# A change to a kernel

A Trainium2 kernel in raw Bass. Each change is traced through the code before it is run; then its result is given, and at the end why.

## The inputs

The reference program's inputs, by name, type and shape:

~~~text
L0_attn_u: float32 [8, 512, 128]
L0_attn_dt: float32 [64]
L0_attn_A: float32 [64]
L0_attn_Bmat: float32 [128, 64]
L0_attn_C: float32 [64, 128]
L0_attn_D: float32 [128]
L0_attn_norm_w: float32 [128]
L0_ffn_w_red: float32 [128, 16]
L0_ffn_wg: float32 [8, 16]
L0_ffn_W1: float32 [8, 128, 256]
L0_ffn_b1: float32 [8, 256]
L0_ffn_W2: float32 [8, 256, 128]
L0_ffn_b2: float32 [8, 128]
L0_c: float32 [8, 128]
L0_wmod: float32 [128, 768]
L1_attn_Wq: float32 [1024, 128]
L1_attn_Wk: float32 [1024, 128]
L1_attn_Wv: float32 [1024, 128]
L1_attn_Wlr: float32 [32, 128]
L1_attn_Wbeta: float32 [32, 128]
L1_attn_Wo: float32 [128, 1024]
L1_attn_W_in_init: float32 [1, 64, 16, 64]
L1_attn_W_out_init: float32 [1, 64, 16, 64]
L1_ffn_Wg: float32 [128, 8]
L1_ffn_W1: float32 [8, 128, 512]
L1_ffn_b1: float32 [8, 512]
L1_ffn_W2: float32 [8, 512, 128]
L1_ffn_b2: float32 [8, 128]
L1_c: float32 [8, 128]
L1_wmod: float32 [128, 768]
~~~

## The kernel

This version passes the check below. Parts that the changes do not touch are left out, as marked.

~~~python
from contextlib import ExitStack
import concourse.bass as bass
from concourse import mybir
ALU = mybir.AluOpType
ACT = mybir.ActivationFunctionType
AX_X = mybir.AxisListType.X
F32 = mybir.dt.float32
BF16 = mybir.dt.bfloat16
I32 = mybir.dt.int32
ds = bass.ds
P = 128
B, L, C = 8, 512, 128
BP = B // 2
# ... lines 14 to 27 left out
TILES0 = T + E
GRP = 4
# ... lines 30 to 34 left out
SA, CA, GA, SB, CB, GB = range(6)
# ... lines 36 to 38 left out
    def link(self, ins):
        ins.then_inc(self.sem, 1)
        self.k += 1
        self.eng.wait_ge(self.sem, self.base + self.k)
# ... lines 43 to 52 left out
def program(nc, A):
    ctx = ExitStack()
    with ctx:
# ... lines 56 to 60 left out
        mod = [sb(f"mod{l}", [P, BP * 6 * C]) for l in range(2)]
        ident = sb("ident", [P, P])
# ... lines 63 to 68 left out
        before, before_own, all_ones, own_ones, first_half = (masks[:, n * P:(n + 1) * P] for n in range(5))
        pair_no = sb("pair_no", [P, 2 * T], BF16)
        iota_b = sb("iota_b", [P, 8 * P], BF16)
        rows_b = sb("rows_b", [P, 2 * T], BF16)
        consts = sb("consts", [P, 128])
        iota_t, first_w, edges, tile_no = (consts[:, a:b] for a, b in ((0, 40), (40, 48), (56, 88), (88, 120)))
        part_no, batch_bit = consts[:, 120:121], consts[:, 121:122]
        arena = sb("arena", [P, 31744])
        def view(at, n, dt=F32):
            v = arena[:, at:at + n]
            return v if dt is F32 else v.bitcast(dt)
        sums, var, rstd = small[:, 0:T], small[:, 32:32 + T], small[:, 64:64 + T]
        ln_eps, rms_eps = small[:, 96:97], small[:, 97:98]
        dt2, a2, dts, decay = (small[:, 98 + n:99 + n] for n in range(4))
        dt_terms = small[:, 102:106]
        mod_cols = [small[:, 448 + 32 * l:480 + 32 * l] for l in range(2)]
        psum = ctx.enter_context(nc.psum_tensor("psum", [P, 4096], F32))
        ps = [psum[:, 1024 * i:1024 * (i + 1)] for i in (0, 2, 1, 3)]
        xn = [[view(2048 * k + 1024 * u, W8) for u in range(2)] for k in range(2)]
        h_rows = [view(4096 + 1024 * u, W8) for u in range(2)]
        sq = view(6144, W8)
        rms, ups = ([view(7168 + 1024 * k + L * u, L) for u in range(2)] for k in range(2))
        stats = view(9216, 6 * T)
        xs = [view(9472 + 1024 * u, W8) for u in range(2)]
        a_bc = view(11520, L)
        spread = view(12032, 3 * T)
        states = [view(19712 + L * u, L) for u in range(2)]
        nb, bmat, normw = view(20736, S), view(20800, S), view(20864, 1)
        cmat, d_bc = view(20880, C), view(23024, C)
        c_gated, d_gated = ([view(21008 + 512 * k + C * bp, C) for bp in range(BP)] for k in range(2))
        gate_sign, gate_size = (view(22032 + 496 * n, 496) for n in range(2))
        ct, cth = view(23408, 16), view(23424, 16)
        st = [view(28672 + 512 * l, 512) for l in range(2)]
        wm = [view(29696 + 768 * l, 768) for l in range(2)]
        w1a, w2a, b2a = view(12288, E * F0), view(14336, E * F0), view(18432, E * C)
        w1x = [view(16384 + 1024 * u, GRP * F0) for u in range(2)]
        logits, shifted, e_exp, pick, onehot, cum, rank = (view(19456 + 256 * n, T * E) for n in range(7))
        onehot_b = view(21504, T * E // 2, BF16)
        n_cmp = view(21632, 320)
        tile_hot = view(21952, T * 40 // 2, BF16)
        tile_b, tile_nb = view(22592, T // 2, BF16), view(22608, T // 2, BF16)
# ... lines 110 to 117 stand in the diff
        mx, m2, slot_f, tile_f, row_f, score, e_sum, n_tiles, t_end, t_start = (route[:, 32 * n:32 * n + 32] for n in range(10))
        wk, pos, e_of, keep = (route[:, 320 + 64 * n:384 + 64 * n] for n in range(4))
        id_f = route[:, 576:656]
        ids_i = route[:, 656:696].bitcast(I32)
        t_exp_i = route[:, 696:736].bitcast(I32)
        slot_i = route[:, 736:800].bitcast(I32)
        tile_i = route[:, 800:832].bitcast(I32)
        t_exp_f = route[:, 864:904]
        b1c = route[:, 848:864]
        wg1 = route[:, 992:1000]
        w1s = view(24064, E * F1)
        w2s = view(19840, E * F1)
        b1t, b2b = view(14336, E * 4), view(14400, E * C)
        pick1, sh1, pr1, sh2 = view(15488, 256), view(15744, 256), view(16000, 256), view(17536, 256)
        oh1, up_to = view(16256, 256, BF16), view(16512, 256, BF16)
        numbers, rhs1 = view(17024, 512, BF16), view(18752, 1024, BF16)
        rk1, scr1, cap1 = view(17792, 256), view(18048, 512), view(16768, E)
        first, second = view(16784, 32, BF16), view(16816, 32, BF16)
        pos_hot = view(0, T * P, BF16)
        gx1, o1_st = ([view(2048 * k + 256 * e, 2 * C) for e in range(E)] for k in range(2))
        xg1 = view(5120, 2 * C)
        hg1 = [view(5632 + 1024 * u, 4 * 2 * C) for u in range(2)]
        back1 = view(0, 2 * BP * W8)
        weights = [view(at, W8) for at in (8192, 9216, 10240, 11264, 12288, 13312, 28160, 29184)]
        h_dram = [nc.dram_tensor(f"h_rows{f}", (B * L, C), F32, kind="Internal").ap() for f in range(2)]
        o_dram = nc.dram_tensor("o_rows", (TILES0 * P, C), F32, kind="Internal").ap()
        y_dram = nc.dram_tensor("y_rows", (P + 2 * B * L, C), F32, kind="Internal").ap()
        group_stats, group_mv, group_rstd, group_bias = (small[:, a:b] for a, b in ((0, 24), (24, 32), (32, 36), (36, 40)))
        n2_stats, n2_mv, n2_rstd, n2_bias = ([route[:, 904 + 40 * u + a:904 + 40 * u + b] for u in range(2)]
                                             for a, b in ((0, 24), (24, 32), (32, 36), (36, 40)))
        hq = view(6144, T * P)
        qk = [view(2048 * u, 2048) for u in range(2)]
        th = [view(4096 + 1024 * u, 1024) for u in range(2)]
        vT = [view(6144 + 1024 * u, 1024) for u in range(2)]
        v_tok = [view(8192 + 1024 * u, 1024) for u in range(2)]
        p_tok, k_tok, g_tok = view(10240, 1024), view(11264, 1024), view(12288, 1024)
        oT, w_outT = view(13312, 1024), view(14336, 1024)
        last_oT = oT, w_outT
        zs_at, eye_at = 15360, 23488
        zs = [view(zs_at + 2048 * u, 2048) for u in range(2)]
        wd, lr = view(19456, 1024), view(20480, 1024)
# ... lines 159 to 177 left out
        mod_mm, mod_out, cols_set = sem("mod_mm"), sem("mod_out"), sem("cols_set")
# ... lines 179 to 206 left out
        gathered = [sem(f"gathered{u}") for u in range(2)]
        x_turned, xg_ready, h_mm, hb_ready, hg_ready, w1_chosen, o_mm, o_ready = (
            sem("ex_" + n) for n in ("x_turned", "xg_ready", "h_mm", "hb_ready", "hg_ready", "w1_chosen", "o_mm", "o_ready"))
# ... lines 210 to 218 left out
        def tiles(ap, i, n=NC):
            return ap[:, ds(i * (n * C), n * C)].rearrange("p (t c) -> p t c", c=C)
        def mod_of(l, bp, j):
            return mod[l][:, ds(bp * (6 * C) + j * C, C)]
# ... lines 223 to 227 left out
        def after(eng, sem, n):
            if n > 0:
                eng.wait_ge(sem, n)
# ... lines 231 to 247 left out
        def group_tiles(c):
            x3 = x_sb[:, :].rearrange("p (b t c) -> p b t c", b=BP, t=NC)[:, :, c, :]
            return back[c % 2].rearrange("p (b c) -> p b c", c=C), x3, mod[0][:, :].rearrange("p (b j c) -> p b j c", j=6, c=C)[:, :, GB, :]
        def second_rows(c):
            rows = hT[:, 0:T * P].rearrange("p (b t c) -> p b t c", b=BP, t=NC)[:, :, c, :]
            m = mod[1][:, :].rearrange("p (b j c) -> p b j c", j=6, c=C)
# ... lines 254 to 256 left out
        def apart(eng):
            eng.sem_inc(passed, 1)
        def experts_of(eng, g):
            four = eng.value_load(t_exp_i[0:1, ds(g, 1)], min_val=0, max_val=E ** GRP - 1)
            return [((four >> (3 * t)) & (E - 1)).with_bounds(min_val=0, max_val=E - 1) for t in range(GRP)]
        @block.sync
        def _(sp):
# ... lines 264 to 319 left out
            for bp in range(BP):
                sp.wait_ge(fr_rows, bp + 1)
                sp.dma_start(h_dram[0][bp * NC * P:(bp + 1) * NC * P, :].rearrange("(t p) c -> p t c", p=P),
# ... lines 323 to 331 left out
            with sp.Fori(0, TILES0 // GRP // 2) as i:
                for u in range(2):
                    g = i * 2 + u
                    sp.wait_ge(o_ready, g * GRP + GRP + 1)
                    sp.dma_start(o_dram[ds(g * (GRP * P), GRP * P), :].rearrange("(t p) c -> p t c", p=P),
                                 o_st[u].rearrange("p (t c) -> p t c", c=C)).then_inc(o_stored[u], 16)
            for u in range(2):
                sp.wait_ge(o_stored[u], 16 * (TILES0 // GRP // 2) + 16)
# ... lines 340 to 346 left out
            def store_rows(c):
                sp.wait_ge(h_ready, c + 1)
                sp.dma_start(h_dram[1].rearrange("(b t p) c -> p b t c", b=BP, p=P)[:, :, c, :], second_rows(c)[0]).then_inc(h_stored[0], 16)
# ... lines 350 to 373 left out
        def _(pool):
            chain = Chain(pool, pool_step)
            chain.link(pool.memset(ident[:, :], 0.0))
# ... lines 377 to 380 left out
            chain.link(pool.affine_select(out=ident[:, :], in_=ident[:, :], compare_op=ALU.not_equal, fill=1.0, base=0,
# ... lines 382 to 384 left out
            chain.link(pool.affine_select(out=masks[:, 0:2 * P].rearrange("q (k p) -> q k p", k=2), in_=masks[:, 0:2 * P].rearrange("q (k p) -> q k p", k=2),
                               compare_op=ALU.is_gt, fill=0.0, base=0, pattern=[[0, 2], [1, P]], channel_multiplier=-1))
            chain.link(pool.memset(before_own[0:CH, CH:P], 0.0))
            chain.link(pool.memset(own_ones[0:CH, CH:P], 0.0))
            chain.link(pool.memset(own_ones[CH:P, 0:CH], 0.0))
            chain.link(pool.memset(first_half[CH:P, :], 0.0))
            chain.link(pool.memset(first_half[0:CH, 0:CH], 0.0))
            imprecise = dict(allow_small_or_imprecise_dtypes=True)
            chain.link(pool.iota(iota_b[:, :], pattern=[[1, P], [0, 8]], base=0, channel_multiplier=0, **imprecise))
            chain.link(pool.iota(iota_t, pattern=[[1, 40]], base=0, channel_multiplier=0, **imprecise))
            chain.link(pool.iota(first_w, pattern=[[-1, E]], base=E, channel_multiplier=0, **imprecise))
            chain.link(pool.iota(edges, pattern=[[P, T]], base=0, channel_multiplier=0, **imprecise))
            chain.link(pool.iota(pair_no[:, :], pattern=[[T, 2], [1, NC], [NC, BP]], base=P, channel_multiplier=0, **imprecise))
            chain.link(pool.iota(tile_no, pattern=[[1, T]], base=0, channel_multiplier=0, **imprecise))
            chain.link(pool.iota(part_no, pattern=[[0, 1]], base=0, channel_multiplier=1, **imprecise))
            chain.link(pool.memset(batch_bit[0:CH], 0.0))
            chain.link(pool.memset(batch_bit[CH:P], 1.0))
            pool.sem_inc(consts_made, 1)
            for u in range(2):
                chain.link(pool.memset(xs[u], 0.0))
                pool.sem_inc(o_stored[u], 16)
            pool.sem_inc(consts_made, 1)
            for k, bp in FRONT_NORMS:
                pool.wait_ge(fr_rates[k], bp + 1)
                after(pool, fr_turned[k], bp - 1)
                for t in range(ACT_TILES, NC):
                    n = bp * NC + t
                    last = pool.tensor_scalar(xn[k][bp % 2][:, t * C:(t + 1) * C], x_sb[:, n * C:(n + 1) * C],
                                              rstd[:, n:n + 1], sums[:, n:n + 1], ALU.mult, ALU.add)
                last.then_inc(fr_normed_too[k], 1)
            finish(pool, 1)
            def rows_of(table, n):
                return bass.IndirectOffsetOnAxis(ap=table[:, n:n + 1], axis=0)
            def gather_back(n):
                c, bp = divmod(n, BP)
                after(pool, group_taken, c - 1)
                apart(pool)
                pool.indirect_dma_start(back[c % 2][:, bp * C:(bp + 1) * C], None, o_dram[:, :], rows_of(slot_i, bp * NC + c),
                                        bounds_check=TILES0 * P - 1, oob_is_err=False).then_inc(back_in[c % 2], 16)
            pool.wait_ge(tokens_set, BP + 1)
            for u in range(2):
# ... lines 426 to 435 stand in the diff
                gather_back(n)
            pool.wait_ge(w_set, 16 * 80)
            def decay(w, k, t, done):
                w4 = w[t % BP].rearrange("r (b p c) -> r b p c", b=2, c=D)
                d4 = wd[:, tile_of(t) * 32:tile_of(t) * 32 + 32].rearrange("r (b k p) -> r k b p", b=2, k=2)[:, k]
                pool.tensor_tensor(w4, w4, d4.unsqueeze(3).to_broadcast([P, 2, HP, D]), ALU.mult).then_inc(done, 1)
            def decay_out(t):
                pool.wait_ge(pe_ow, t + 1)
                after(pool, wout_new, t - 3)
                decay(w_out, 1, t, wout_dec)
            def decay_in(t):
                pool.wait_ge(pe_z, 2 * t + 2)
                after(pool, win_new, t - 3)
                decay(w_in, 0, t, win_dec)
            def rate(x, k, t, done):
                x3 = x.rearrange("r (h d) -> r h d", d=D)
                pool.tensor_tensor(x3, x3, lr[:, tile_of(t) * 32 + k * H:tile_of(t) * 32 + k * H + H].unsqueeze(2).to_broadcast([P, H, D]),
                                   ALU.mult).then_inc(done, 1)
            def scale_v(t):
                pool.wait_ge(vtok_out, t + 1)
                pool.wait_ge(group_rates, t // BP + 1)
                rate(v_tok[t % 2], 1, t, v_scaled)
            def scale_k(t):
                pool.wait_ge(ktok_out, t + 1)
                pool.wait_ge(group_rates, t // BP + 1)
                rate(k_tok, 0, t, k_scaled)
            def normalise_p(t, k, done):
                pool.wait_ge(z_summed, t + 1 + (k if t == TZ - 1 else 0))
                if t >= TU:
                    z3 = zs[t % 2][:, k * 1024:(k + 1) * 1024].rearrange("r (h n) -> r h n", n=CH)
                    pool.tensor_tensor(z3, z3, z_rec[t % 2][:, 16 * k:16 * k + 16].unsqueeze(2).to_broadcast([P, 16, CH]), ALU.mult).then_inc(done, 1)
                    return
                z4 = zs[t % 2].rearrange("r (s k b n) -> r s k b n", s=8, k=2, b=2)[:, :, k]
                r3 = z_rec[t % 2].rearrange("r (s k b) -> r s k b", s=8, k=2)[:, :, k]
                pool.tensor_tensor(z4, z4, r3.unsqueeze(3).to_broadcast([P, 8, 2, CH]), ALU.mult).then_inc(done, 1)
            def make_g(t):
                pool.wait_ge(am_done, t + 1)
                pool.tensor_tensor(g_tok, g_tok, p_tok, ALU.mult).then_inc(g_done, 1)
            def add_y(t):
                pool.wait_ge(y_scaled, t + 1)
                x = x_sb[:, tile_of(t) * C:(tile_of(t) + 1) * C]
# ... lines 477 to 543 left out
            def fetch_rows(e):
                apart(pool)
                for t in range(2):
                    pool.indirect_dma_start(gx1[e][:, t * C:(t + 1) * C], None, h_dram[1][:, :], rows_of(ids_i, e + E * t),
                                            bounds_check=B * L - 1, oob_is_err=False).then_inc(slots_in[e % AHEAD], 16)
            def scatter_rows(e):
                pool.wait_ge(o_ready, TILES0 + 1 + e + 1)
                apart(pool)
                for t in range(2):
                    pool.indirect_dma_start(y_dram[:, :], rows_of(ids_i, e + (2 * E + E * t)), o1_st[e][:, t * C:(t + 1) * C], None,
# ... lines 554 to 563 left out
        def _(act):
# ... lines 565 to 583 left out
            def columns_out(l):
                act.wait_ge(mod_mm, 1 + (2 * BP + 1) * l)
                act.activation(mod_cols[l], ps[1][:, 0:32], ACT.Copy).then_inc(mod_out, 1)
            def modulation_out(l, bp):
                act.wait_ge(mod_mm, 2 + BP * l + bp)
                act.activation(mod[l][:, bp * 6 * C:(bp + 1) * 6 * C], ps[(2 if l == 0 else 0) + bp % 2][:, 0:6 * C], ACT.Copy
                               ).then_inc(mod_out, 1)
# ... lines 591 to 680 left out
            def bring_experts(g, u):
                of = experts_of(act, g)
                for t, e in enumerate(of):
                    last = act.activation(w1x[u][:, t * F0:(t + 1) * F0], w1a[:, ds(e * F0, F0)], ACT.Copy)
                last.then_inc(w1_chosen, 1)
            def gelu(g, u):
                act.wait_ge(hb_ready, g * GRP + GRP)
# ... lines 688 to 692 left out
            with act.Fori(0, TILES0 // GRP // 2 - 1) as i:
# ... lines 694 to 696 left out
            for u in range(2):
                gelu(TILES0 // GRP - 2 + u, u)
# ... lines 699 to 872 left out
            def make_weights(n):
                k, bp = divmod(n, BP)
                for t in range(NC):
                    at = k * T + t * BP + bp
                    last = act.activation(weights[n][:, t * P:(t + 1) * P], ident[:, :], ACT.Copy, scale=wk[:, at:at + 1])
# ... lines 878 to 881 left out
            g0 = TILES0 // GRP
            act.wait_ge(f1_b, 64)
            for e in range(E):
                act.wait_ge(h_mm, e + (TILES0 + 1))
# ... lines 886 to 891 left out
        def _(dve):
# ... lines 893 to 915 left out
            def hold_gate(l, j):
                g = mod[l][:, :].rearrange("p (b j c) -> p b j c", j=6, c=C)[:, :, j, :]
                for half in (slice(0, 2), slice(2, 4)):
                    h = g[:, half]
                    t3, t4 = (x[:, 0:2 * C].rearrange("p (b c) -> p b c", c=C) for x in (gate_sign, gate_size))
                    chain.link(dve.tensor_scalar(t3, h, 0.0, 2.0, ALU.is_ge, ALU.mult))
                    chain.link(dve.scalar_tensor_tensor(t4, h, -1.0, h, ALU.mult, ALU.max))
                    chain.link(dve.tensor_scalar(t4, t4, 0.25, None, ALU.max))
                    chain.link(dve.scalar_tensor_tensor(h, t3, -1.0, t4, ALU.add, ALU.mult))
# ... lines 925 to 957 left out
            dve.wait_ge(mod_out, 1)
# ... lines 959 to 967 left out
            dve.wait_ge(mod_out, 1 + BP)
            hold_gate(0, GA)
            for bp in range(BP):
                last = dve.tensor_tensor(c_gated[bp], cmat, mod_of(0, bp, GA), ALU.mult)
                chain.link(dve.tensor_tensor(d_gated[bp], d_bc, mod_of(0, bp, GA), ALU.mult))
            dve.sem_inc(a0_gates, 1)
# ... lines 974 to 1009 left out
            hold_gate(0, GB)
# ... lines 1011 to 1056 left out
            slot_tiles = iota_b[:, 0:320].rearrange("p (s t) -> p s t", t=8).unsqueeze(1).to_broadcast([P, T // 8, 40, 8])
            chain.link(dve.tensor_tensor(t4(tile_hot), slot_tiles, over_s(tile_b), ALU.is_equal))
            dve.tensor_tensor(t4(t_rhs[:, 0:T * 40]), t4(tile_hot), over_s(tile_nb), ALU.mult)
            dve.tensor_scalar(t_rhs[:, T * 40:T * 80], tile_hot, part_no, None, ALU.mult).then_inc(rhs_ready, 1)
            for i in range(T // 8):
                slots_hot(r_hot, i)
            dve.wait_ge(ids_mm, 1)
            chain.link(dve.tensor_copy(id_f, ps[2][:, 0:80]))
            chain.link(dve.scalar_tensor_tensor(id_f[:, 0:40], id_f[:, 0:40], float(P), id_f[:, 40:80], ALU.mult, ALU.add))
            dve.tensor_copy(ids_i, id_f[:, 0:40]).then_inc(tokens_set, 1)
            c3 = n_cmp.rearrange("p (t e) -> p t e", e=E)
            chain.link(dve.tensor_tensor(c3, iota_t.unsqueeze(2).to_broadcast([P, 40, E]), over_t(t_end[:, 0:E], 40), ALU.is_ge))
            chain.link(dve.tensor_reduce(t_exp_f, c3, AX_X, ALU.add))
            chain.link(dve.tensor_scalar(t_exp_f, t_exp_f, float(E - 1), None, ALU.min))
            g4 = t_exp_f.rearrange("p (g t) -> p t g", t=GRP)
            packed = g4[:, GRP - 1, :]
            for t in range(GRP - 2, -1, -1):
                chain.link(dve.scalar_tensor_tensor(packed, packed, float(E), g4[:, t, :], ALU.mult, ALU.add))
            dve.tensor_copy(t_exp_i[:, 0:TILES0 // GRP], packed).then_inc(experts_set, 1)
            dve.wait_ge(ex_done, 1)
            chain.link(dve.tensor_reduce(e_sum, te(e_exp), AX_X, ALU.add))
            chain.link(dve.reciprocal(score, e_sum))
            dve.tensor_copy(own_f, own_ones)
            dve.wait_ge(mod_out, 2 * BP + 2)
            plus = mod_cols[1].rearrange("c (k s b) -> c k s b", k=2, s=2)[:, :, 0, :]
            dve.tensor_scalar(plus, plus, 1.0, None, ALU.add).then_inc(own_set, 1)
            m = mod[1][:, :].rearrange("p (b j c) -> p b j c", j=6, c=C)
            chain.link(dve.tensor_scalar(m[:, :, CB, :], m[:, :, CB, :], 1.0, None, ALU.add))
            dve.wait_ge(f0_w, 64)
            dve.wait_ge(experts_set, BP + 1)
            def add_bias1(g, u):
                of = experts_of(dve, g)
                for t, e in enumerate(of):
                    dve.wait_ge(h_mm, g * GRP + (t // 2 * 2 + 2))
                    of_tile = lambda ap: ap[:, t * F0:(t + 1) * F0].rearrange("p (j s) -> p j s", j=2)
                    dve.tensor_tensor(of_tile(hb[u]), of_tile(ps[1 + u]), b1c[:, ds(e * 2, 2)].unsqueeze(2).to_broadcast([P, 2, P]),
                                      ALU.add).then_inc(hb_ready, 1)
            def add_bias2(g, u, n):
                of = experts_of(dve, g)
                dve.wait_ge(o_stored[u], n * 16 + 16)
                dve.wait_ge(o_mm, g * GRP + GRP)
# ... lines 1098 to 1117 stand in the diff
            add_bias2(last, 1, last // 2)
# ... lines 1119 to 1124 stand in the diff
                dve.wait_ge(back_in[c % 2], c // 2 * 64 + 64)
                chain.link(dve.tensor_tensor(b3, b3, of_tiles, ALU.mult))
                chain.link(dve.tensor_tensor(b3, b3, gates, ALU.mult))
                dve.tensor_tensor(x3, x3, b3, ALU.add).then_inc(group_taken, 1)
            def group_measure(c):
                dve.wait_ge(group_taken, c + 1)
                for bp in range(BP):
                    t = bp * NC + c
                    last = dve.bn_stats(group_stats[:, bp * 6:(bp + 1) * 6], x_sb[:, t * C:(t + 1) * C])
                last.then_inc(group_measured, 1)
                dve.wait_ge(group_measured, c + 1)
                for bp in range(BP):
                    last = dve.bn_aggr(group_mv[:, 2 * bp:2 * bp + 2], group_stats[:, bp * 6:(bp + 1) * 6])
                last.then_inc(group_var, 1)
            def group_rate(c):
                dve.wait_ge(group_std, c + 1)
                chain.link(dve.reciprocal(group_rstd, group_rstd))
                mv = group_mv.rearrange("p (b k) -> p b k", k=2)
                dve.scalar_tensor_tensor(group_bias, mv[:, :, 0], -1.0, group_rstd, ALU.mult, ALU.mult).then_inc(group_rated, 1)
            def group_rates_out(c):
                dve.wait_ge(group_summed, c + 1)
                sums_of = ps[1 if c else 0]
                dve.tensor_scalar(wd.rearrange("r (b t g) -> r b t g", b=BP, t=NC)[:, :, c, :],
                                  sums_of[:, 768:896].rearrange("r (b g) -> r b g", b=BP), BASE_WD * 0.5 / CH, BASE_WD * 0.5, ALU.mult, ALU.add)
                for k in range(2):
                    f = BASE_LR * (0.25, 0.5)[k]
                    last = dve.tensor_scalar(lr.rearrange("r (b t k h) -> r b t k h", b=BP, t=NC, k=2)[:, :, c, k, :],
                                             sums_of[:, 512:640].rearrange("r (b k h) -> r b k h", b=BP, k=2)[:, :, k, :],
                                             f / CH, f, ALU.mult, ALU.add)
                last.then_inc(group_rates, 1)
            def second_out(c):
                dve.wait_ge(n2_turned, BP + c + 1)
                dve.tensor_copy(hq[:, c * 512:(c + 1) * 512], ps[3][:, c % 2 * 512:c % 2 * 512 + 512]).then_inc(n2_back, 1)
            def second_stats(c, bp):
                t = bp * NC + c
                dve.wait_ge(x_added, 4 * c + bp + 1)
                return dve.bn_stats(n2_stats[c % 2][:, bp * 6:(bp + 1) * 6], x_sb[:, t * C:(t + 1) * C])
            def second_moments(c):
                dve.wait_ge(n2_measured, BP + c + 1)
                for bp in range(BP):
                    last = dve.bn_aggr(n2_mv[c % 2][:, 2 * bp:2 * bp + 2], n2_stats[c % 2][:, bp * 6:(bp + 1) * 6])
# ... lines 1166 to 1230 left out
            def gate_y(t):
                dve.wait_ge(pe_y, t + 1)
                after(dve, x_added, t)
                dve.tensor_tensor(y_gated, y_bank(t), mod_of(1, t % BP, GA), ALU.mult).then_inc(y_scaled, 1)
# ... lines 1235 to 1347 left out
            et = lambda ap: ap.rearrange("p (e t) -> p e t", t=2 * T)
            by_e = oh1.rearrange("p (t e) -> p e t", e=E)
            dve.tensor_tensor(et(numbers[:, 0:512]), by_e, over_e2(pair_no[:, :], E), ALU.mult)
            chain.link(dve.tensor_scalar(et(numbers[:, 512:1024]), by_e, part_no, None, ALU.mult))
            dve.wait_ge(ex_done, 2)
            chain.link(dve.tensor_reduce(e_sum, te(pr1), AX_X, ALU.add))
            chain.link(dve.scalar_tensor_tensor(row_f, e_sum, 1e-9, tile_f, ALU.mult, ALU.add))
            chain.link(dve.tensor_scalar(row_f, row_f, 1.0, None, ALU.add))
            chain.link(dve.reciprocal(wk[:, 0:T], row_f))
            dve.tensor_tensor(wk[:, T:2 * T], wk[:, 0:T], tile_f, ALU.mult).then_inc(wk_set, 1)
            dve.wait_ge(cnt_done, 2)
            ranks, total = ps[2][:, 0:512], ps[2][:, 512:512 + E]
            half = T * E
            dve.tensor_tensor(scr1[:, 0:half], ranks[:, 0:half], oh1[:, 0:half], ALU.mult)
            chain.link(dve.tensor_scalar(cap1, total, float(CAP), None, ALU.min))
            chain.link(dve.tensor_tensor(te(rk1), te(ranks[:, half:2 * half]), over_t(cap1), ALU.add))
            chain.link(dve.tensor_tensor(scr1[:, half:2 * half], rk1, oh1[:, half:2 * half], ALU.mult))
            chain.link(dve.tensor_reduce(pos, te(scr1), AX_X, ALU.add))
            beyond = keep
            dve.tensor_scalar(first, pos, float(P), None, ALU.is_lt)
            chain.link(dve.tensor_scalar(beyond, pos, float(P), None, ALU.is_ge))
            dve.scalar_tensor_tensor(rows_b[:, :], beyond, -float(P), pos, ALU.mult, ALU.add)
            chain.link(dve.scalar_tensor_tensor(second, pos, float(CAP), beyond, ALU.is_lt, ALU.mult))
            r4 = rhs1.rearrange("p (j r t) -> p j r t", j=2, t=2 * T)
            for j, tile in enumerate((first, second)):
                last = dve.tensor_tensor(r4[:, j], numbers.rearrange("p (r t) -> p r t", t=2 * T), over_e2(tile, 2 * E), ALU.mult)
            last.then_inc(rhs_ready, 1)
            for n in range(2 * T // 8):
                slots_hot(pos_hot, n)
            dve.wait_ge(ids_mm, 2)
            id3 = id_f[:, 0:32].rearrange("p (j m) -> p j m", j=2)
            found = ps[0][:, 0:32].rearrange("p (j m) -> p j m", j=2)
            pair3, in3 = id3[:, :, 0:E], id3[:, :, E:2 * E]
            off3, row3 = (id_f[:, 32 + 16 * n:48 + 16 * n].rearrange("p (j e) -> p j e", j=2) for n in range(2))
            chain.link(dve.tensor_copy(id3, found))
            dve.tensor_scalar(off3, pair3, float(P + T), -float(B * L), ALU.is_ge, ALU.mult)
            chain.link(dve.scalar_tensor_tensor(row3, pair3, float(P), in3, ALU.mult, ALU.add))
            chain.link(dve.scalar_tensor_tensor(row3, row3, -float(P * P), off3, ALU.add, ALU.add))
            dve.tensor_scalar(ids_i[:, 0:2 * E].rearrange("p (j e) -> p j e", j=2), row3, 0.0, None, ALU.max).then_inc(ids_set, 1)
            dve.wait_ge(ids_set, BP + 1)
            chain.link(dve.scalar_tensor_tensor(row3, in3, float(2 * T), pair3, ALU.mult, ALU.add))
# ... lines 1389 to 1395 stand in the diff
                dve.wait_ge(o_mm, e + (TILES0 + 1))
                dve.tensor_tensor(o1_st[e].rearrange("p (t c) -> p t c", c=C),
                                  ps[3][:, u * 512:u * 512 + 2 * C].rearrange("p (t c) -> p t c", c=C),
                                  over_tiles(b2b[:, e * C:(e + 1) * C], 2), ALU.add).then_inc(o_ready, 1)
            dve.wait_ge(f1_b, 64)
            slot_rows_out(0)
            for e in range(1, E):
                slot_rows_out(e)
                if e >= 2:
                    results_out(e - 2)
            results_out(E - 2)
            results_out(E - 1)
            for n in range(2 * BP):
                bp, h = n // 2, n % 2
                y3 = tiles(back1, 4 * bp + h, 4)
                dve.wait_ge(y_sum, n + 1)
                chain.link(dve.tensor_tensor(y3, ps[bp][:, h * 512:(h + 1) * 512].rearrange("p (t c) -> p t c", c=C),
                                             over_tiles(mod[1][:, (bp * 6 + GB) * C:(bp * 6 + GB + 1) * C], 4), ALU.mult))
                dve.tensor_tensor(tiles(x_sb, n, 4), tiles(x_sb, n, 4), y3, ALU.add).then_inc(x_final, 1)
            finish(dve, 3)
        @block.tensor
        def _(pe):
            def keep_warm(n, out):
                for _ in range(n):
                    pe.matmul(out, ident[:, :], ident[:, :], start=True, stop=True)
            def rows_half(r):
                return slice(r * CH, r * CH + CH)
            def columns(l):
                pe.wait_ge(wm_in[l], 16)
                pe.wait_ge(cond_spread, l + 1)
                for k, j in enumerate((CA, SA, CB, SB)):
                    mm = pe.matmul(ps[1][:, k * B:(k + 1) * B], wm[l][:, j * C:(j + 1) * C],
                                   st[l].rearrange("k (b n) -> k b n", n=CH)[:, :, 0], start=True, stop=True)
                mm.then_inc(mod_mm, 1)
            def modulation(l, bp):
                out = ps[(2 if l == 0 else 0) + bp % 2]
                for a, b in ((0, 512), (512, 768)):
                    mm = pe.matmul(out[:, a:b], st[l][:, bp * P:(bp + 1) * P], wm[l][:, a:b], start=True, stop=True)
                mm.then_inc(mod_mm, 1)
            def turn_rows(k, bp, out):
                pe.wait_ge(fr_normed[k], bp + 1)
                pe.wait_ge(fr_normed_too[k], bp + 1)
                for t in range(NC):
                    for be in range(2):
                        mm = pe.transpose(out[:, be * L + t * CH:be * L + (t + 1) * CH], xn[k][bp % 2][rows_half(be), t * C:(t + 1) * C],
                                          ident[rows_half(be), rows_half(be)])
# ... lines 1442 to 1457 left out
            def back_and_gate(bp):
                pe.wait_ge(fr_hT[1], bp + 1)
                for t in range(NC):
                    at = (bp * NC + t) * P
                    for r in range(2):
                        mm = pe.transpose(ps[1][:, r * L + t * CH:r * L + (t + 1) * CH], hT[rows_half(r), at:at + P],
                                          ident[rows_half(r), rows_half(r)])
# ... lines 1465 to 1473 left out
            for bp in range(2, BP):
                pe.wait_ge(mod_out, bp)
                modulation(0, bp)
            pe.wait_ge(mod_out, 1)
            turn_rows(0, 1, ps[1])
            pe.wait_ge(mod_out, 1 + BP)
            pe.wait_ge(a0_gates, 1)
            up_and_squares(0)
            pe.wait_ge(a0_sq, 1)
            turn_rows(0, 2, ps[0])
            pe.wait_ge(gw, 35)
            pe.transpose(ps[3][0:16, 0:E], wg_n[0:E, :], ident[0:E, 0:E]).then_inc(gw, 1)
            pe.wait_ge(gw, 37)
            pe.matmul(ps[3][:, 512:512 + E], wred_t[0:16, :], wg_t[0:16, :], start=True, stop=True).then_inc(gw, 1)
            pe.wait_ge(a0_rms, 1)
            up_and_squares(1)
            pe.wait_ge(gw, 39)
            pe.wait_ge(a0_gates, 2)
            read_states(0)
            pe.wait_ge(a0_sq, 2)
            turn_rows(0, 3, ps[1])
            pe.wait_ge(a0_rms, 2)
            up_and_squares(2)
            read_states(1)
            pe.wait_ge(a0_sq, 3)
            turn_rows(1, 0, ps[0])
            pe.wait_ge(a0_rms, 3)
            up_and_squares(3)
            read_states(2)
            pe.wait_ge(a0_rms, 4)
            back_and_gate(0)
            pe.wait_ge(fr_hT[1], 1)
            turn_rows(1, 1, ps[0])
            read_states(3)
            pe.wait_ge(fr_rows, 1)
            back_and_gate(1)
            pe.wait_ge(fr_hT[1], 2)
            turn_rows(1, 2, ps[0])
            pe.wait_ge(fr_rows, 2)
            back_and_gate(2)
            pe.wait_ge(fr_hT[1], 3)
# ... lines 1515 to 1521 stand in the diff
            pe.matmul(ps[3][:, 512:512 + T * E], all_ones, onehot_b, start=True, stop=True).then_inc(cnt_done, 1)
            for bp in range(BP):
                if bp >= 2:
                    pe.wait_ge(mod_out, BP + bp)
                modulation(1, bp)
            pe.wait_ge(mod_out, 1 + 2 * BP)
            columns(1)
            pe.wait_ge(rhs_ready, 2)
            for t in range(T):
                if t % 8 == 0:
                    pe.wait_ge(hot_made, t // 8 + 1)
                mm = pe.matmul(ps[2][:, 0:80], hot_of(r_hot, t), t_rhs.rearrange("p (k i s t) -> p k i s t", k=2, i=T // 8, t=8)[:, :, t // 8, :, t % 8],
                               start=(t == 0), stop=(t == T - 1))
            mm.then_inc(ids_mm, 1)
            pe.wait_ge(f0_w, 64)
            pe.wait_ge(experts_set, BP + 1)
# ... lines 1538 to 1544 stand in the diff
                pe.wait_ge(w1_chosen, g + 1)
# ... lines 1546 to 1552 stand in the diff
                pe.wait_ge(hg_ready, g + 1)
                pe.wait_ge(o_ready, g * GRP + 1)
                for t, e in enumerate(of):
                    for j in range(2):
                        mm = pe.matmul(ps[3][:, t * C:(t + 1) * C], hb[u][:, (2 * t + j) * P:(2 * t + j + 1) * P],
# ... lines 1558 to 1563 stand in the diff
            with pe.Fori(0, (last - 1) // 2) as i:
                for g, u, n in ((i * 2 + 1, 0, i + 1), (i * 2 + 2, 1, i + 1)):
                    first_product(g, 1 - u)
                    turn_x(g + 1, u, n)
                    second_product(g - 1, u)
            first_product(last, 1)
            second_product(last - 1, 0)
            second_product(last, 1)
            finish(pe, 2)
            def group_turn(c):
                pe.wait_ge(group_normed, c + BP)
                for bp in range(BP):
                    mm = pe.transpose(ps[1][:, 512 + bp * P:512 + (bp + 1) * P], group_x[:, bp * C:(bp + 1) * C], ident[:, :])
                mm.then_inc(group_turned, 1)
            def group_tokens(c):
                pe.wait_ge(group_hT, c + 2)
                for bp in range(BP):
                    at = (bp * NC + c) * P
                    mm = pe.matmul(ps[1 if c else 0][:, 512 + bp * 64:512 + (bp + 1) * 64], hT[:, at:at + P], w_lb, start=True, stop=True)
                mm.then_inc(group_tok, 1)
            def group_sum(c):
                pe.wait_ge(group_tanh, c + 1)
                t3 = t_tok.rearrange("r (b g) -> r b g", b=BP)
                out = ps[1 if c else 0]
                pe.matmul(out[:, 512:640].rearrange("r (b g) -> r b g", b=BP), own_f, t3[:, :, 0:32], start=True, stop=True)
                for x in range(2):
                    for be in range(2):
                        mm = pe.matmul(out[half(x), 768:896].rearrange("r (b e g) -> r b e g", b=BP, e=2)[:, :, be, :],
                                       own_f[:, be * CH:(be + 1) * CH], t3[:, :, 32 + 16 * x:48 + 16 * x], start=True, stop=True)
                mm.then_inc(group_summed, 1)
            def project(t, j, bank, done, upper=None):
                at = tile_of(t) * P
                for p in range(HP):
                    if p == HP // 2 and upper:
                        pe.wait_ge(*upper)
                    mm = pe.matmul(ps[bank][:, p * P:(p + 1) * P], w_qkv[:, j * HD + p * P:j * HD + (p + 1) * P], hT[:, at:at + P],
                                   start=True, stop=True)
                mm.then_inc(done, 1)
            def half(q):
                return slice(q * D, q * D + D)
            def col(*at):
                n = 0
                for k, size in at:
                    n = n * size + k
                return slice(n * D, n * D + D)
            def heads(js):
                for j in js:
                    for e in range(2):
                        for be in range(2):
# ... lines 1613 to 1695 left out
            def second_turn(c):
# ... lines 1697 to 1699 left out
                for bp in range(BP):
                    at = (bp * NC + c) * P
                    mm = pe.transpose(ps[3][:, c % 2 * 512 + bp * P:c % 2 * 512 + (bp + 1) * P], hT[:, at:at + P], ident[:, :])
# ... lines 1703 to 1715 left out
            def first_turn(bp):
                return pe.transpose(first_out(bp), group_x[:, bp * C:(bp + 1) * C], ident[:, :])
# ... lines 1718 to 1875 left out
            g0 = TILES0 // GRP
            def turn_slots(e):
                pe.wait_ge(slots_in[e % AHEAD], e // AHEAD * 32 + 32)
                for t in range(2):
                    mm = pe.transpose(ps[0][:, t * P:(t + 1) * P], gx1[e][:, t * C:(t + 1) * C], ident[:, :])
                mm.then_inc(x_turned, 1)
            def slots_first(e):
                pe.wait_ge(xg_ready, e + (g0 + 1))
# ... lines 1884 to 1887 left out
            def slots_second(e):
                u = e % 2
                pe.wait_ge(hg_ready, e + (g0 + 1))
                if e >= 2:
                    pe.wait_ge(o_ready, TILES0 + 1 + e - 1)
# ... lines 1893 to 1898 left out
            keep_warm(18, ps[2][:, 0:P])
# ... lines 1900 to 1909 left out
            keep_warm(48, ps[0][:, 0:P])
# ... lines 1911 to 1953 left out
~~~

## The check

Each version is built for the chip and then run in the instruction-level simulator with its race detector on. The run must end, and the outputs must be finite and agree with the reference within bounds. A version can fail by a data race, a semaphore race, a deadlock, NaN or inf, wrong values, a read of memory that it has not written, or a refusal by the build. The simulator fills memory that was never written with NaN and refuses most reads of bytes that still belong to an earlier tile.

## Change 1, to the kernel above

~~~diff
--- before.py
+++ after.py
@@ -110,8 +110,8 @@
         w_gate, wg_n, wg_s, wg_t, wred_t = view(23232, E), view(23240, 16), view(23256, 16), view(23272, E), view(23280, C)
         r_hot = view(0, T * P // 2, BF16)
         t_rhs = view(2048, T * 80 // 2, BF16)
-        gx = [view(4096 + 512 * u, GRP * C) for u in range(2)]
-        xg = view(5120, GRP * C)
+        gx = view(0, TILES0 * C)
+        xg = [view(5120, GRP * C), view(8704, GRP * C)]
         hb = [view(5632 + 1024 * u, GRP * F0) for u in range(2)]
         o_st = [view(7680 + 512 * u, GRP * C) for u in range(2)]
         route = sb("route", [P, 1024])
@@ -426,10 +426,10 @@
                 pool.wait_ge(h_stored[u], 32)
             for g in range(TILES0 // GRP):
                 u = g % 2
-                pool.wait_ge(x_turned, g + 1)
+                after(pool, gathered[u], g // 2 * (16 * GRP))
                 apart(pool)
-                for t in range(GRP):
-                    pool.indirect_dma_start(gx[u][:, t * C:(t + 1) * C], None, h_dram[0][:, :], rows_of(ids_i, g * GRP + t),
+                for t in range(g * GRP, g * GRP + GRP):
+                    pool.indirect_dma_start(gx[:, t * C:(t + 1) * C], None, h_dram[0][:, :], rows_of(ids_i, t),
                                             bounds_check=B * L - 1, oob_is_err=False).then_inc(gathered[u], 16)
             finish(pool, 2)
             for n in range(4 * BP):
@@ -1098,20 +1098,19 @@
                 for t, e in enumerate(of):
                     dve.tensor_tensor(o_st[u][:, t * C:(t + 1) * C], ps[3][:, t * C:(t + 1) * C], b2a[:, ds(e * C, C)],
                                       ALU.add).then_inc(o_ready, 1)
-            def rows_out(g):
-                dve.wait_ge(x_turned, g + 3)
-                dve.tensor_copy(xg, ps[0][:, 0:GRP * C]).then_inc(xg_ready, 1)
+            def rows_out(g, u):
+                dve.wait_ge(x_turned, g + 1)
+                dve.tensor_copy(xg[u], ps[0][:, u * 512:u * 512 + GRP * C]).then_inc(xg_ready, 1)
             last = TILES0 // GRP - 1
             dve.sem_inc(o_ready, 1)
-            rows_out(0)
             hold_gate(1, GA)
+            rows_out(0, 0)
             add_bias1(0, 0)
-            rows_out(1)
-            hold_gate(1, GB)
+            rows_out(1, 1)
             with dve.Fori(0, (last - 1) // 2) as i:
                 for g, u, n in ((i * 2 + 1, 0, i), (i * 2 + 2, 1, i)):
                     add_bias1(g, 1 - u)
-                    rows_out(g + 1)
+                    rows_out(g + 1, u)
                     add_bias2(g - 1, u, n)
             add_bias1(last, 1)
             add_bias2(last - 1, 0, last // 2)
@@ -1119,6 +1118,7 @@
             finish(dve, 2)
             dve.tensor_copy(eye[0:D, :], ident[0:D, 0:D])
             dve.tensor_copy(eye[D:P, :], ident[D:P, D:P]).then_inc(eye_set, 1)
+            hold_gate(1, GB)
             def group_take(c):
                 b3, x3, gates = group_tiles(c)
                 of_tiles = score.rearrange("p (b t) -> p b t", t=NC)[:, :, c].unsqueeze(2).to_broadcast([P, BP, C])
@@ -1389,7 +1389,7 @@
             chain.link(dve.tensor_scalar(off3, row3, 0.0, part_no, ALU.is_equal, ALU.mult))
             chain.link(dve.tensor_tensor(ids_i[:, 2 * E:4 * E].rearrange("p (j e) -> p j e", j=2), off3, row3, ALU.add))
             def slot_rows_out(e):
-                dve.wait_ge(x_turned, e + (TILES0 // GRP + 3))
+                dve.wait_ge(x_turned, e + (TILES0 // GRP + 1))
                 dve.tensor_copy(xg1, ps[0][:, 0:2 * C]).then_inc(xg_ready, 1)
             def results_out(e):
                 u = e % 2
@@ -1515,7 +1515,6 @@
             turn_rows(1, 3, ps[0])
             pe.wait_ge(fr_rows, 3)
             back_and_gate(3).then_inc(lg_mm, 1)
-            pe.sem_inc(x_turned, 2)
             finish(pe, 1)
             pe.wait_ge(rhs_ready, 1)
             pe.matmul(ps[3][:, 0:T * E], before, onehot_b, start=True, stop=True)
@@ -1538,7 +1537,7 @@
             def turn_x(g, u, n):
                 pe.wait_ge(gathered[u], n * (16 * GRP) + 16 * GRP)
                 for t in range(GRP):
-                    mm = pe.transpose(ps[0][:, t * P:(t + 1) * P], gx[u][:, t * C:(t + 1) * C], ident[:, :])
+                    mm = pe.transpose(ps[0][:, u * 512 + t * P:u * 512 + (t + 1) * P], gx[:, ds(g * (GRP * C) + t * C, C)], ident[:, :])
                 mm.then_inc(x_turned, 1)
             def first_product(g, u):
                 pe.wait_ge(xg_ready, g + 1)
@@ -1546,7 +1545,7 @@
                 for t in range(GRP):
                     for j in range(2):
                         mm = pe.matmul(ps[1 + u][:, (2 * t + j) * P:(2 * t + j + 1) * P], w1x[u][:, (2 * t + j) * P:(2 * t + j + 1) * P],
-                                       xg[:, t * P:(t + 1) * P], start=True, stop=True)
+                                       xg[u][:, t * P:(t + 1) * P], start=True, stop=True)
                     mm.then_inc(h_mm, 1)
             def second_product(g, u):
                 of = experts_of(pe, g)
@@ -1558,6 +1557,7 @@
                                        w2a[:, ds(e * F0 + j * C, C)], start=(j == 0), stop=(j == 1))
                     mm.then_inc(o_mm, 1)
             last = TILES0 // GRP - 1
+            keep_warm(24, ps[3][:, 0:P])
             turn_x(0, 0, 0)
             first_product(0, 0)
             turn_x(1, 1, 0)
~~~

### Trace

1. Hunks in order.
 - Views: `gx` becomes one `view(0, TILES0 * C)`; `xg` becomes two buffers, at 5120 and 8704.
 - Pool: the wait on `x_turned` becomes a wait on `gathered[u]`; gathers go to tile `t` of 40.
 - DVE: `rows_out(g, u)` waits `g + 1` and reads `ps[0]` at `u * 512`; `hold_gate(1, GA)` moves ahead of `rows_out(0, 0)`, and `hold_gate(1, GB)` moves behind `finish(dve, 2)`.
 - `slot_rows_out` waits for 2 less.
 - PE: `sem_inc(x_turned, 2)` goes; `turn_x` writes half `u` of `ps[0]` from `gx` at a register offset; `first_product` reads `xg[u]`; `keep_warm(24, ps[3][:, 0:P])` is added.

2. Sizes. P = 128 and B·L = 4096 tokens give T = 32, which agrees with `iota_b[:, 0:320]` and `[P, 40, E]`: E = 8 and TILES0 = 40. `gx` is 40·128 = 5120 words, 0..5120. `xg[0]` is 5120..5632, `hb` 5632..7680, `o_st` 7680..8704 and `xg[1]` 8704..9216. These abut without overlap. The arena does not grow.

3. Do gathers into `gx` overwrite live bytes? `r_hot` is 0..2048 and `t_rhs` 2048..3328. PE reads both in the `ps[2][:, 0:80]` matmuls, whose last one increments `ids_mm`. DVE does `dve.wait_ge(ids_mm, 1)` before computing `ids_i`, and that copy increments `tokens_set`. Pool waits `tokens_set` to BP + 1 before any gather, so both are dead. `h_rows` (4096..6144) is read by the stores to `h_dram[0]`; the context line `pool.wait_ge(h_stored[u], 32)` precedes the loop, two stores of 16 per semaphore. `xn` (0..4096) is read by the PE's `turn_rows`, earlier on the PE queue than the `ids_mm` matmuls, and the Trainium skill's TensorE page has matmuls complete in program order. The range is free.

4. `xg[1]` at 8704..9216: the old owner printed is `ups[1]` (8704..9216), used in the front part. `stats` starts at 9216. `v_tok`, `hq` and `weights` over this range belong to later parts. Left-out lines could hold another view there; none printed does.

5. Gather counts. g = 0 and 1 wait for nothing; g = 2 waits `gathered[0] >= 64`; g = 8 waits 256; g = 9 waits `gathered[1] >= 256`. Each round of four DMAs adds 64, and PE waits `n * 64 + 64`: g = 0 → 64, g = 2 has n = 1 → 128, g = 9 has n = 4 → 320. Could a later round's increments satisfy an earlier wait, the trap that the Trainium skill's DMA page describes for two DMAs sharing a semaphore? The pool wait holds round n + 1 on that semaphore until round n has fully landed, so the value cannot exceed 64·(n + 1) while round n is incomplete. Within a round, the full 64 needs all four.

6. Does removing the pool's wait on `x_turned` expose a WAR? Each tile now has its own 128 columns of `gx`, written once. Closed.

7. `x_turned` counts. Turn g raises it to g + 1, and `rows_out(g)` waits for g + 1. After ten turns it is 10. `slot_rows_out(0)` waits 0 + 10 + 1 = 11, which the first `turn_slots` gives. All printed users are shifted together.

8. PE and DVE by hand. PE: turn 0 (bank half 0), first 0, turn 1 (half 1). Loop with last = 9, i = 0..3: first 1, turn 2 u=0, second 0; first 2, turn 3 u=1, second 1; finally turn 9 u=1. DVE: rows 0, bias1 0, rows 1; bias1 1, rows 2 with u=0, bias2 0; and so on.
 - Half 0 rewritten by turn 2: PE passed `xg_ready >= 2` in first 1, so rows 0 and 1 are read out. Turn 9 follows first 8, which waits 9.
 - `xg[0]` rewritten by rows 2: it needs `x_turned >= 3`, and turn 2 is behind first 0 and first 1 on PE.
 - `first_product(2, 0)` reads `xg[0]`, filled by rows 2; `first_product(1, 1)` reads `xg[1]`, filled by rows 1. Parities match.
 - Progress: bias1 0 needs first 0, which needs only rows 0; rows 1 needs turn 1, behind first 0. No cycle.

9. PSUM. `ps[0]` is banks 0 and 1, so the halves are separate banks. Earlier occupants are `modulation(1, 0)` and `(1, 2)`; `pe.wait_ge(mod_out, 1 + 2 * BP)` covers ACT's reads. `ps[1]` columns 0:32 are read by `columns_out(1)`; DVE waits `mod_out >= 2 * BP + 2` before rows 0, and PE needs `xg_ready` before first 0. Ordered still.

10. `keep_warm` writes bank 6. Its previous data are the counts at `ps[3][:, 0:T * E]`, used by DVE on the way to `tile_b`, ahead of the second `rhs_ready` and of `experts_set`, for both of which PE waits. Next is `second_product(0)`, same queue, with `start=True`. No reader is between.

11. Operand legality: `gx[:, ds(g * (GRP * C) + t * C, C)]` as a transpose input. With g = 9 the end is 5120, in bounds. PE already takes a register offset in `w2a[:, ds(...)]`, but there as the moving operand, whereas the first product uses copies in `w1x`. The transpose may place `gx` as the stationary operand. The Trainium skill does not say that a register offset is barred there; a refusal remains possible, not shown.

12. `hold_gate(1, GA)` earlier: `mod[1]` is complete by the `mod_out` wait, and the scratch `gate_sign`/`gate_size` (22032.., 22528..) overlies `tile_hot` and `tile_b`, used by DVE alone in printed lines and already consumed.

13. `hold_gate(1, GB)` later: the GB columns of `mod[1]` have their printed reader at the very end (`back1`), behind it on DVE. `group_tiles` uses `mod[0]`. The scratch 22032..22288 and 22528..22784 now is written after `finish(dve, 2)`, beside `gather_back` and other new work. Printed views of that part end at 21504 (`lr`) and resume at 23488 (eye); `w2s` belongs to the last experts. Where `back`, `group_x` and `t_tok` lie is left out, so an overlap can be neither shown nor excluded.

14. Weighing: every count, bank and buffer printed closes. The riskiest new access is the gather over `r_hot` and `t_rhs`, closed by `pool.wait_ge(tokens_set, BP + 1)`. Left over are the moved gate scratch, which would be a race if a hidden view shares it, and the register-offset transpose. The forecast is a pass, with the scratch as the main doubt.

Verdict before the run: it passes the check (chance of passing: 66 in 100).

### Result

The version was refused by the build.

~~~text
AssertionError: a register-held lhsT / LDWEIGHTS address is not supported with float32 operands
  line 1951, in kernel: program(nc, A)
  line 1416, in program: @block.tensor
  line 1567, in _: turn_x(g + 1, u, n)
  line 1540, in turn_x: mm = pe.transpose(ps[0][:, u * 512 + t * P:u * 512 + (t + 1) * P], gx[:, ds(g * (GRP * C) + t * C, C)], ident[:, :])
~~~

## Trying a fix

Step 11 found it: line 1540 makes float32 `gx` the `lhsT`, and line 1567 gives it `g + 1` from `pe.Fori`. A repair must make that offset a build-time number; unrolling the PE loop does so and keeps the forty-tile `gx`, whereas static buffers would undo it.

~~~diff
--- before.py
+++ after.py
@@ -1562,5 +1562,5 @@
             first_product(0, 0)
             turn_x(1, 1, 0)
-            with pe.Fori(0, (last - 1) // 2) as i:
+            for i in range((last - 1) // 2):
                 for g, u, n in ((i * 2 + 1, 0, i + 1), (i * 2 + 2, 1, i + 1)):
                     first_product(g, 1 - u)
~~~

With a Python `i`, every `g` on PE is an integer and each transpose slice has a fixed start; order and counts stay the same. `w2a` keeps its register offset as the moving operand. The unrolled code calls `experts_of` ten times on PE, so register space is a new risk. The moved `hold_gate(1, GB)` scratch may still meet a left-out view, which the refusal would have hidden. A pass is more likely than not. Chance of passing: 69 in 100.

The patched version failed with a data race.

~~~text
RaceCondition: Single-core race (core 0)
WRITE(arena) without proper synchronization with prior op WRITE(arena) which is DVE instruction #336, but this WRITE is only synchronized with DVE instructions through #333. The current op is SDMA packets on SWDGE queue 0 (qPoolDynamic) engines 0,1,2,3,4,5,6,7,8,9,10,11,12,13,14,15 (#44 on engine 0).
Prior Instruction I-4076 : DVE TensorScalarPtr out=[dt.float32@arena_set+22032:[[31744, 128], [1, 256]]] in=[dt.float32@mod1_set+640:[[3072, 128], [768, 2], [1, 128]], 0, 2] op0=AluOpType.is_ge reverse0=False op1=AluOpType.mult reverse1=False apply_transpose=False is_tensor_scalar_addr=False is_scalar_tensor_tensor=False is_tensor_tensor_scan=False negate_second_output=False  update:S[dve_step]++1
[cut]
~~~

### A second try, on top of the first

The unrolled loop cured the refusal: the build now passes and a race that it hid shows. DVE instruction #336 reads `mod1` at 640, which is GB·C = 5·128, and writes 256 words at 22032: it opens `hold_gate(1, GB)` in `gate_sign`. The later write is a DMA on the Pool queue, likely a `gather_back` into `back`, whose place is left out. It is ordered only through DVE #333; between stand the two `eye` copies, so the signal is likely that of `finish(dve, 2)`. The change moved the gate behind that line, as step 13 feared. A repair must put both halves' scratch writes ahead of `finish(dve, 2)`. The old place, behind `rows_out(1, 1)`, is proven by the passing kernel; a place just before `finish` might meet early loads. The cut hides nothing needed.

~~~diff
--- before.py
+++ after.py
@@ -1108,4 +1108,5 @@
             add_bias1(0, 0)
             rows_out(1, 1)
+            hold_gate(1, GB)
             with dve.Fori(0, (last - 1) // 2) as i:
                 for g, u, n in ((i * 2 + 1, 0, i), (i * 2 + 2, 1, i)):
@@ -1119,5 +1120,4 @@
             dve.tensor_copy(eye[0:D, :], ident[0:D, 0:D])
             dve.tensor_copy(eye[D:P, :], ident[D:P, D:P]).then_inc(eye_set, 1)
-            hold_gate(1, GB)
             def group_take(c):
                 b3, x3, gates = group_tiles(c)
~~~

All eight gate instructions of GB now precede `finish(dve, 2)` on DVE, so the Pool gathers are ordered behind the scratch writes, as in the passing kernel. The new `gx` and `xg` end below 22032, and no semaphore count changes, since the chain keeps its number of steps. The gather tiles, split PSUM halves and unrolled loop remain. A further race in left-out code, hidden by this stop, is the remaining risk; a pass is likely. Chance of passing: 84 in 100.

The patched version passed the check.

The run confirms the pair of mends for the check, though the patched version was not run on a chip. The patch cures both faults. It gives up the PE hardware loop and the later place of `hold_gate(1, GB)`; the rest of the change stays. "A repair must put both halves' scratch writes ahead" is too strong: scratch words that `back` does not share would also do. "A repair must make that offset a build-time number" and "static buffers would undo it" are too strong as well: a copy of the rows into a fixed buffer ahead of the transpose, as `bring_experts` makes for `w1x`, could give PE a fixed address and keep the forty-tile `gx`. That the racing DMA is a `gather_back` was inferred, since `back` is left out and the printed part of the message does not say where in `arena` the DMA writes. That the signal at DVE #333 is that of `finish(dve, 2)` was inferred too, since the lines of `finish` are left out.

## Why change 1 failed

The deciding rule comes from the message: a float32 stationary operand needs an address fixed at build time. A matmul computes `lhsT.T @ rhs` and a transpose `out = in.T @ identity`, so the data slice is the stationary operand. Before the change `gx[u]` took a Python `u`, and in `turn_x` the loop register reached only the wait's count.

The second fault has its own rule: a semaphore signal does not order what follows it on its engine. Scratch written after `finish(dve, 2)` is not covered by that signal, so a Pool DMA that starts on it may write the same words too early. Before the change, `hold_gate(1, GB)` stood ahead of that line, and its chained writes were covered.

On a chip. The build refuses this version, so no program exists and nothing reaches a chip.

The trace in hindsight. Step 11 reached the place and left it open: "The transpose may place `gx` as the stationary operand." That was not open, and "Step 11 found it" in the first try says too much. With `out = in.T @ identity` against `lhsT.T @ rhs`, the slice has to be the stationary operand.

The printed code also hints at the ban. `bring_experts` has ACT copy the register-chosen expert into the fixed `w1x[u]`, and the first product uses `w1x[u]` as its lhsT, while the register offset into `w2a` is used directly as the rhs. Step 11 noticed this contrast and drew from it only that a refusal was possible.

Steps 13 and 14 were right to doubt the moved gate scratch: once the refusal was gone, that scratch raced. Step 14 ranked the risks wrongly, though: it called the gather over `r_hot` and `t_rhs` the riskiest new access and the scratch the main doubt, while the register-offset transpose decided the run. A forecast of a pass did not give the doubt enough weight, since the move took the writes out from under the signal of `finish(dve, 2)`. The counts of steps 5, 7 and 8 hold on recount. Step 8's "which needs only rows 0" leaves out the printed `pe.wait_ge(w1_chosen, g + 1)`, which waits for ACT; this did not decide the result.

To carry over. When a change gives a float32 transpose or matmul an offset held in a register, whether from a hardware loop or from `value_load`, work out which operand is stationary: this builder refuses a register-held lhsT address for float32. Code that copies a register-chosen weight to a fixed buffer first is a hint of that rule. When a change moves work behind a phase's closing signal, check who may reuse its scratch on that signal.
